# A change to a kernel

A Trainium2 kernel in Tile. Each change is traced through the code before it is run; then its result is given, and at the end why.

## The inputs

The reference program's inputs, by name, type and shape:

~~~text
x: float32 [8, 2048, 64]
adj: float32 [2048, 2048]
L0_gnn_H: float32 [2048, 64]
L0_gnn_W: float32 [64, 64]
L0_gnn_W_ind: float32 [64, 64]
L0_gnn_a_node: float32 [64]
L0_gnn_a_gn: float32 [64]
L0_gnn_a_ge: float32 [64]
L0_gnn_fcW: float32 [64, 128]
L0_gnn_fcb: float32 [128]
L0_gnn_av: float32 [128]
L1_gnn_W: float32 [64, 64]
L2_gnn_node_embeddings: float32 [2048, 16]
L2_gnn_weights_pool: float32 [16, 4, 64, 64]
L2_gnn_bias_pool: float32 [16, 64]
L3_gnn_intervention_value: float32 [1, 64]
L3_gnn_W1: float32 [64, 128]
L3_gnn_b1: float32 [64]
L3_gnn_W2: float32 [64, 64]
L3_gnn_b2: float32 [64]
~~~

## The kernel

This version passes the check below. Parts that the changes do not touch are left out, as marked.

~~~python
from contextlib import ExitStack
import concourse.bass as bass
import concourse.tile as tile
from concourse import mybir
from concourse.masks import make_identity, make_upper_triangular
from concourse._compat import with_exitstack
F32 = mybir.dt.float32
F32R = mybir.dt.float32r
BF16 = mybir.dt.bfloat16
I32 = mybir.dt.int32
U32 = mybir.dt.uint32
U8 = mybir.dt.uint8
# ... lines 13 to 15 left out
PSUM = bass.MemoryType.PSUM
DRAM = bass.MemoryType.DRAM
# ... lines 18 to 20 left out
BINS = 16
# ... lines 22 to 54 left out
):
    nc = tc.nc
    B, N, F = x.shape
    E = h_ne.shape[1]
    D = emb.shape[1]
    P = 128
    NT = N // P
    NP = B // 2
    C = 512
    NCH = N // C
    JT = C // P
    BF = B * F
    assert 2 * F == P and 2 * E == P and fc_w.shape[1] == P and B == 8 and N % C == 0 and BF == C
    const = ctx.enter_context(tc.tile_pool(name="const", bufs=1))
    dram = ctx.enter_context(tc.tile_pool(name="dram", bufs=1, space=DRAM))
    adj_pool = ctx.enter_context(tc.tile_pool(name="adj", bufs=1, side="right"))
    def cols(c, n=C):
        return slice(c * n, (c + 1) * n)
    turn = [0]
    def evacuate(dst, src):
        turn[0] ^= 1
        if turn[0]:
            nc.scalar.copy(dst, src)
        else:
            nc.vector.tensor_copy(dst, src)
    def on_diagonal(pool, w, name):
        t = pool.tile([P, P], F32, name=name)
        nc.vector.memset(t, 0.0)
        for b in range(2):
            nc.sync.dma_start(t[b * F:(b + 1) * F, b * F:(b + 1) * F], w)
        return t
    def column(pool, v, name, times):
        n = v.shape[0]
        t = pool.tile([P, 1], F32, name=name)
        for i in range(times):
            nc.sync.dma_start(t[i * n:(i + 1) * n, :], v.rearrange("(n o) -> n o", o=1))
        return t
    def to_rows(psum, tag, bufs, tiles):
        t = psum.tile([P, C], F32, tag=tag, name=tag, bufs=bufs)
        for j, a in enumerate(tiles):
            nc.tensor.transpose(t[:, cols(j, P)], a, ident)
        return t
    def layernorm(pool, r, dst, groups=2 * JT):
        mean = pool.tile([P, groups], F32, tag="ln_m", name="ln_m", bufs=2)
        nc.vector.tensor_reduce(mean, r, AX.X, ALU.add)
        xc = pool.tile([P, groups, F], F32, tag="ln_c", name="ln_c", bufs=1)
        nc.vector.scalar_tensor_tensor(
            xc, mean[:, :, None].to_broadcast([P, groups, F]), -1.0 / F, r,
            op0=ALU.mult, op1=ALU.add,
        )
        nc.scalar.activation(r, xc, AF.Square)
        var = pool.tile([P, groups], F32, tag="ln_v", name="ln_v", bufs=2)
        nc.vector.tensor_reduce(var, r, AX.X, ALU.add)
        vare = pool.tile([P, groups], F32, tag="ln_e", name="ln_e", bufs=2)
        nc.vector.tensor_scalar(vare, var, 1.0 / F, EPS, op0=ALU.mult, op1=ALU.add)
        rstd = pool.tile([P, groups], F32, tag="ln_r", name="ln_r", bufs=2)
        nc.gpsimd.tensor_tensor(rstd, vare, neg_half[:, :groups], ALU.pow)
        nc.vector.tensor_tensor(dst, xc, rstd[:, :, None].to_broadcast([P, groups, F]), ALU.mult)
    def grouped(a):
        return a.rearrange("p t (b f) -> p (t b) f", f=F)
    def split(pool, src, tag, bufs, shape):
        hi = pool.tile(shape, F32R, tag=f"{tag}h", name=f"{tag}h", bufs=bufs)
        lo = pool.tile(shape, F32R, tag=f"{tag}l", name=f"{tag}l", bufs=bufs)
        nc.scalar.copy(hi, src)
        nc.vector.tensor_tensor(lo, src, hi, ALU.subtract)
        return hi, lo
    def mm(*args, **kw):
        tc.keep_in_program_order(nc.tensor.matmul(*args, **kw))
    def transpose(dst, src):
        tc.keep_in_program_order(nc.tensor.transpose(dst, src, ident))
    ident = const.tile([P, P], F32, name="ident")
    make_identity(nc, ident)
    ident_r = const.tile([P, P], F32R, name="ident_r")
    nc.vector.tensor_copy(ident_r, ident)
# ... lines 129 to 134 left out
    dinv = const.tile([P, NT], F32, name="dinv")
    rank4 = const.tile([P, NP, NT], U32, name="rank4")
    wrong = const.tile([P, 6], F32, name="wrong")
    nc.vector.memset(wrong, 0.0)
    hy_scope = ExitStack()
    hy = hy_scope.enter_context(tc.tile_pool(name="hy", bufs=1))
    tab2 = hy.tile([P, C], F32R, name="tab2")
    ts2 = hy.tile([P, 16], F32R, name="ts2")
    order = hy.tile([P, NT], U32, name="order")
    tri2 = hy.tile([P, P], BF16, name="tri2")
    nc.vector.memset(tri2, 0.0)
# ... lines 146 to 151 stand in the diff
    adj = [adj_pool.tile([P, N], F32R, name=f"adj{t}") for t in range(NT)]
    with tc.tile_pool(name="pa", bufs=1) as pa, tc.tile_pool(name="pa_ps", bufs=1, space=PSUM) as pps:
        m_n = pa.tile([P, NT, E], F32, name="m_n")
        nc.sync.dma_start(m_n, h_ne.rearrange("(t p) e -> p t e", p=P))
        bd66 = pa.tile([P, 2, F + 2], F32, name="bd66")
# ... lines 157 to 163 left out
        for i, v in enumerate((a_node, a_gn)):
            nc.sync.dma_start(a2[:, i:i + 1], v.rearrange("(n o) -> n o", o=1))
        fcb_col = column(pa, fc_b, "fcb_col", 1)
        av_col = column(pa, av, "av_col", 1)
        fcz = pa.tile([P, 2, P], F32, name="fcz")
        nc.vector.memset(fcz, 0.0)
        for b in range(2):
            nc.sync.dma_start(fcz[b * F:(b + 1) * F, b, :], fc_w)
        age = pa.tile([E, F], F32, name="age")
        nc.sync.dma_start(age, bass.AP(tensor=a_ge.tensor, offset=a_ge.offset, ap=[[0, E], [1, F]]))
        xt = {}
        for t in range(NT):
            xt[t] = pa.tile([P, NP, P], F32, tag="xt", name=f"xt{t}", bufs=4)
# ... lines 177 to 180 left out
        for b in range(2):
            s = slice(b * F, (b + 1) * F)
# ... lines 183 to 199 left out
        gt = pa.tile(bins, F32, name="gt")
        nc.vector.tensor_tensor(gt, deg[:, :, None].to_broadcast(bins), i16, ALU.is_gt)
        gts = pa.tile([P, BINS], F32, name="gts")
        nc.vector.tensor_reduce(gts, gt.rearrange("p t b -> p b t"), AX.X, ALU.add)
        gtb = pa.tile([P, BINS], BF16, name="gtb")
        nc.vector.tensor_copy(gtb, gts)
# ... lines 206 to 220 left out
        nc.vector.tensor_tensor(gt, oh, pr, ALU.mult)
        rank = pa.tile([P, NT], F32, name="rank")
        nc.vector.tensor_reduce(rank, gt, AX.X, ALU.add)
        for p in range(NP):
            nc.vector.tensor_scalar(rank4[:, p, :], rank, float(NP), float(p), op0=ALU.mult, op1=ALU.add)
# ... lines 226 to 235 left out
        wide = [P, NT, NT]
# ... lines 237 to 251 left out
        po = pps.tile([P, 2, NT], F32, tag="sm", name="po", bufs=2)
# ... lines 253 to 339 left out
        for b in range(2):
            pf = pps.tile([P, NP, E], F32, tag="sm", name="pf", bufs=2)
# ... lines 342 to 365 left out
    def load_x(dst, p, c):
        for b in range(2):
            eng = nc.sync if b == 0 else nc.scalar
            eng.dma_start(
                dst[:, :, b * F:(b + 1) * F],
                x[2 * p + b, c * C:(c + 1) * C, :].rearrange("(t p) f -> p t f", p=P),
            )
    def product(pool, psum, chunk, plus_identity=False):
        u = [psum.tile([P, C], F32, tag=f"u{c}", name=f"u{c}", bufs=1) for c in range(NCH)]
        for k in range(NCH):
            both = split(pool, chunk(k), "v", 2, [P, JT, P])
            for j in range(JT):
                t = k * JT + j
                for i, half in enumerate(both):
                    for c in range(NCH):
                        own = plus_identity and k == c
                        ends = t == NT - 1 and i == 1
                        nc.tensor.matmul(
                            u[c], lhsT=half[:, j, :], rhs=adj[t][:, cols(c)],
                            start=t == 0 and i == 0, stop=ends and not own,
                        )
                        if own:
                            nc.tensor.matmul(
                                u[c][:, cols(j, P)], lhsT=half[:, j, :], rhs=ident_r,
                                start=False, stop=ends,
                            )
        return u
    with ExitStack() as pb_scope:
        pb = pb_scope.enter_context(tc.tile_pool(name="pb", bufs=1))
        pps = pb_scope.enter_context(tc.tile_pool(name="pb_ps", bufs=1, space=PSUM))
        inv_row = pb.tile([P, N], F32, name="inv_row")
        def products():
# ... lines 398 to 402 left out
            part = {}
# ... lines 404 to 416 left out
            for p in range(NP):
                for g in range(2):
                    own = (2 * g, 2 * g + 1)
                    u = {c: pps.tile([P, C], F32, tag=f"u{c}", name=f"u{c}", bufs=1) for c in own}
                    for t in range(NT):
# ... lines 422 to 434 left out
                            pdc = pps.tile([P, NT], F32, tag="mm", name="pdc", bufs=3)
# ... lines 436 to 444 left out
                        if p == 0 and g == 0 and t in (8, 9, 10, 11):
                            c = t - 8
                            pt = pps.tile([P, C], F32, tag="mm", name="pinv", bufs=3)
# ... lines 448 to 450 left out
                            nc.scalar.copy(inv_row[:, cols(c)], pt)
                    for c in own:
                        ut = pb.tile([P, C], F32, tag="ut", name="ut", bufs=2)
                        nc.vector.tensor_tensor(ut, u[c], inv_row[:, cols(c)], ALU.mult)
                        nc.sync.dma_start(u0_hbm[p][:, cols(c)], ut)
        filler = products()
        def fill(n):
            for _ in range(n):
                next(filler, None)
        slot = pb.tile([P, N], BF16, name="slot")
        with tc.tile_pool(name="pc", bufs=1) as pc:
            hs = pc.tile([P, NT, E], F32, name="hs")
            for t in range(NT):
                nc.gpsimd.indirect_dma_start(
                    out=hs[:, t, :], out_offset=None, in_=h_ne,
                    in_offset=bass.IndirectOffsetOnAxis(ap=order[:, t:t + 1], axis=0),
                )
            for c in range(NCH):
# ... lines 469 to 471 left out
                pt = pps.tile([P, C], F32, tag="mm", name="pt", bufs=3)
# ... lines 473 to 475 left out
                nc.scalar.copy(mt, pt)
                pcm = pps.tile([P, C], F32, tag="mm", name="pcm", bufs=3)
                mm(pcm, lhsT=tri2, rhs=mt, start=True, stop=True)
                nc.vector.tensor_tensor(slot[:, cols(c)], pcm, mt, ALU.mult)
        pl = pb_scope.enter_context(tc.tile_pool(name="pl", bufs=1))
        def begin(t):
            hrow = pl.tile([P, BF + 8], F32, tag="hrow", name="hrow", bufs=2)
            nc.gpsimd.indirect_dma_start(
                out=hrow, out_offset=None, in_=hs_hbm[:],
                in_offset=bass.IndirectOffsetOnAxis(ap=order[:, t:t + 1], axis=0),
            )
            S = sum(n > t for n in SLOT_TILES)
            both = split(pb, hrow[:, 0:BF], "hr", 2, [P, BF])
            ohs = []
            ps = pps.tile([P, 12, 2, B], F32, tag="ps", name="ps", bufs=1)
            for s in range(S):
                o = pl.tile([P, P], F32R, tag="o", name="o", bufs=17)
                nc.gpsimd.tensor_scalar(o, slot[:, cols(t, P)], float(s + 1), None, op0=ALU.is_equal)
                ohs.append(o)
                mm(ps[:, s].rearrange("p i b -> p (i b)"), lhsT=o, rhs=ts2, start=True, stop=True)
# ... lines 496 to 510 left out
        for t in range(NT):
            S, both, ohs, R, co = now
            acc = pl.tile([P, B, F], F32, tag="acc", name="acc", bufs=2)
            for s in range(S):
                pz = pps.tile([P, C], F32, tag="mm", name="pz", bufs=3)
                for i, (l, r) in enumerate(((ident_r, both[0]), (ident_r, both[1]), (ohs[s], tab2))):
                    mm(pz, lhsT=l, rhs=r, start=i == 0, stop=i == 2)
                if s == 0 and t + 1 < NT:
                    fill(3)
                    now = begin(t + 1)
                fill(10)
# ... lines 522 to 524 left out
                nc.scalar.activation(y, z, AF.Exp, bias=-1.0)
# ... lines 526 to 528 left out
                    nc.vector.tensor_tensor(acc, y, cb, ALU.mult)
                else:
                    nc.vector.tensor_tensor(y, y, cb, ALU.mult)
                    nc.gpsimd.tensor_tensor(acc, acc, y, ALU.add)
            nc.sync.dma_start(gs_hbm[t * P:(t + 1) * P, :], acc.rearrange("p b f -> p (b f)"))
# ... lines 534 to 615 stand in the diff
        bias = cp.tile([P, NT, F], F32, name="bias")
        with tc.tile_pool(name="apt", bufs=1) as ap_:
            el = ap_.tile([P, N], F32R, name="el")
            er = ap_.tile([P, N], F32R, name="er")
            with tc.tile_pool(name="apt0", bufs=1) as a0:
# ... lines 621 to 626 left out
                nc.scalar.copy(el, et)
                nc.scalar.copy(er, et)
                for part, e, rows in ((0, el, (32, 64)), (1, el, (96, 128)), (2, er, (64, 128))):
                    s = slice(*rows)
                    nc.vector.tensor_tensor(e[s, :], et[s, :], e[s, :], ALU.subtract)
# ... lines 632 to 637 left out
                with tc.tile_pool(name="bias_ps", bufs=1, space=PSUM) as xps:
                    nb = C // F
                    for k in range(NT // nb):
                        pb = xps.tile([P, nb, F], F32, tag="bias", name="pb", bufs=2)
# ... lines 642 to 645 left out
                        nc.scalar.copy(bias[:, k * nb:(k + 1) * nb, :], pb)
            with tc.tile_pool(name="apt1", bufs=1) as a1, tc.tile_pool(
                name="apt_ps", bufs=1, space=PSUM
            ) as aps:
                for c in range(NCH):
                    u = [aps.tile([P, C], F32, tag=f"u{p}", name=f"u{p}") for p in range(NP)]
                    acc = a1.tile([P, C], F32, tag="acc", name="acc", bufs=2)
                    for t in range(NT):
                        s = aps.tile([P, C], F32, tag="s", name="s", bufs=3)
                        nc.tensor.matmul(s, lhsT=el[:, cols(t, P)], rhs=er[:, cols(c)], start=True, stop=True)
                        pt = a1.tile([P, C], F32, tag="pt", name="pt", bufs=4)
                        nc.scalar.activation(pt, s, AF.Exp)
                        nc.vector.tensor_scalar(pt, pt, 1.0, None, op0=ALU.max)
                        if t == 0:
                            nc.gpsimd.tensor_copy(acc, pt)
                        else:
# ... lines 662 to 668 stand in the diff
                    rinv = a1.tile([P, C], F32, tag="rinv", name="rinv", bufs=1)
                    nc.vector.reciprocal(rinv, psum_row)
                    for p in range(NP):
                        u3 = a1.tile([P, C], F32, tag="u3", name="u3", bufs=2)
                        nc.vector.tensor_tensor(u3, u[p], rinv, ALU.mult)
                        nc.sync.dma_start(u3_hbm[p][:, cols(c)], u3)
        with tc.tile_pool(name="l2", bufs=1) as lp, tc.tile_pool(name="l2_ps", bufs=1, space=PSUM) as lps:
            OD = F * D
            wp = lp.tile([P, 2, OD], F32, name="wp")
            for k in range(2):
                nc.sync.dma_start(wp[:, k, :], w_pool[k * P:(k + 1) * P, :])
            nc.vector.tensor_tensor(wp[0:F, 0, :], wp[0:F, 0, :], wp[0:F, 1, :], ALU.subtract)
            nc.vector.tensor_scalar(wp[0:F, 1, :], wp[0:F, 1, :], 2.0, None, op0=ALU.mult)
# ... lines 682 to 688 stand in the diff
                    pt = to_rows(lps, "tr", 1, [ut[:, cols(j, P)] for j in range(JT)])
                    evacuate(u1n[:, c * JT:(c + 1) * JT, :], pt.rearrange("p (t f) -> p t f", f=P))
# ... lines 691 to 700 stand in the diff
                    for b in range(2):
                        evacuate(xg[b][F:P, 0, :], pt[halves[b], :])
                    for b in range(2):
                        evacuate(xg[b][0:F, 1, :], u[c][halves[b], :])
                        nc.sync.dma_start(xg[b][F:P, 1, :], u3_hbm[p][halves[b], cols(c)])
                    r = lp.tile([P, JT, 2, F], F32, tag="r", name="r", bufs=1)
                    for b in range(2):
                        for j in range(JT):
                            e_b = emb_n[:, c * JT + j:c * JT + j + 1, :].to_broadcast([P, OH, D])
                            for k in range(OD // C):
                                py = lps.tile([P, OH, D], F32, tag="y", name="py", bufs=3)
# ... lines 712 to 719 left out
                    for b in range(2):
                        nc.gpsimd.tensor_tensor(
                            r[:, :, b, :], r[:, :, b, :], bias[:, c * JT:(c + 1) * JT, :], ALU.add
                        )
                    r3 = r.rearrange("p t b f -> p t (b f)")
                    nc.gpsimd.tensor_tensor(r3, r3, xs, ALU.add)
                    layernorm(lp, grouped(r3), grouped(xs))
    STEPS = 3
    with tc.tile_pool(name="l3", bufs=1) as lp, tc.tile_pool(name="l3_ps", bufs=1, space=PSUM) as lps:
        bd_v = on_diagonal(lp, w31_t[0:F, :], "bd_v")
        bd_e = on_diagonal(lp, w31_t[F:2 * F, :], "bd_e")
        bd_o = on_diagonal(lp, w32_t, "bd_o")
        bd_2 = on_diagonal(lp, w32, "bd_2")
        b1 = column(lp, b31, "b1", 2)
        b2c = column(lp, b32, "b2c", 2)
        ivc = column(lp, iv[0], "ivc", 2)
# ... lines 736 to 744 left out
        for dst, l, r in ((bd_v2, bd_2, bd_v), (bd_e2, bd_2, bd_e), (be[:, 0, :], b2c.to_broadcast([P, P]), bd_e)):
            pm = lps.tile([P, P], F32, tag="mm", name="pm", bufs=2)
            nc.tensor.matmul(pm, lhsT=l, rhs=r, start=True, stop=True)
            nc.vector.tensor_copy(dst, pm)
# ... lines 749 to 762 stand in the diff
            for j in range(JT):
                mm(pr[:, j, :], lhsT=h[:, cols(j, P)], rhs=w, start=True, stop=True)
            src = pr
            if bias is not None:
                src = lp.tile([P, JT, P], F32, tag="src", name="src", bufs=1)
                nc.vector.tensor_tensor(src, pr, bias.to_broadcast([P, JT, P]), ALU.add)
            hi[c] = lp.tile([P, JT, P], F32R, tag=f"hi{c}", name=f"hi{c}", bufs=1)
            lo[c] = lp.tile([P, JT, P], F32R, tag=f"lo{c}", name=f"lo{c}", bufs=1)
            nc.scalar.copy(hi[c], src)
            nc.vector.tensor_tensor(lo[c], src, hi[c], ALU.subtract)
# ... lines 773 to 779 stand in the diff
                nc.vector.tensor_copy(h[:, 0:1], ivc)
            return h
        def finish(p, c, h):
            po = lps.tile([P, JT, P], F32, tag="mm", name="po", bufs=2)
            for j in range(JT):
# ... lines 785 to 791 stand in the diff
                    out[2 * p + b, c * C:(c + 1) * C, :].rearrange("(t p) f -> p t f", p=P),
                    r[:, :, b * F:(b + 1) * F],
                )
        left = lp.tile([P, NT, NCH], F32, name="left")
        checks = [(t, k) for t in range(NT) for k in range(NCH)]
        def check():
            t, k = checks.pop(0)
            a = lp.tile([P, C], F32, tag="a", name="a", bufs=1)
            nc.sync.dma_start(a, adj_t[t * P:(t + 1) * P, cols(k)])
            nc.vector.scalar_tensor_tensor(
                a, a, 1.0, adj[t][:, cols(k)].bitcast(F32), op0=ALU.mult, op1=ALU.not_equal,
                accum_out=left[:, t, k:k + 1],
            )
            if not checks:
# ... lines 806 to 808 left out
                def add_up():
                    pl = lps.tile([1, 1], F32, tag="mm", name="pl", bufs=2)
                    mm(pl, lhsT=total, rhs=ones[:, 0:1], start=True, stop=True)
                    nc.vector.tensor_copy(bad, pl)
                later(40, add_up)
        h = [first_h(0, c) for c in range(NCH)]
        for c in range(NCH):
            factor(c, h[c], bd_e, None)
        for p in range(NP):
            h_next = [None] * NCH
            for step in range(STEPS):
                last = step == STEPS - 1
                w_v, bias = (bd_v, b1) if step == 0 else (bd_v2, b1s)
                for g in range(2):
                    own = (2 * g, 2 * g + 1)
                    u = {c: lps.tile([P, C], F32, tag=f"u{c}", name=f"u{c}", bufs=1) for c in own}
                    for c in own:
                        mm(u[c], lhsT=w_v, rhs=h[c], start=True, stop=False)
                        tick()
                    if last and p + 1 < NP:
                        for c in own:
                            def prepare(c=c):
                                h_next[c] = first_h(p + 1, c)
                            later(2 if g else 40, prepare)
                    for t in range(NT):
                        if checks and t in (2, 7, 12):
                            check()
                        for half in (hi, lo):
                            for c in own:
                                mm(
                                    u[c], lhsT=half[t // JT][:, t % JT, :], rhs=adj[t][:, cols(c)],
                                    start=False, stop=t == NT - 1 and half is lo,
                                )
                                tick()
                        if g == 1 and last and p + 1 < NP and t % JT == JT - 1 and t < NT - 1:
                            later(3, lambda c=t // JT: factor(c, h_next[c], bd_e, None))
                    for i, c in enumerate(own):
                        h[c] = lp.tile([P, C], F32, tag=f"h{c}", name=f"h{c}", bufs=2)
                        if i == 0:
                            nc.scalar.activation(h[c], u[c], AF.Relu, bias=bias)
                        else:
                            nc.vector.tensor_scalar(h[c], u[c], bias, 0.0, op0=ALU.add, op1=ALU.max)
                        if last:
                            later(8 + 6 * i, lambda c=c, h=h[c], p=p: finish(p, c, h))
                        else:
                            at = 8 + 6 * i if g == 1 else 18 + 16 * i
                            later(at, lambda c=c: factor(c, h[c], bd_e2, be))
                    if g == 1 and last and p + 1 < NP:
                        factor(NCH - 1, h_next[NCH - 1], bd_e, None)
            h = h_next
        while pending:
            tick()
@with_exitstack
def tile_gnn_general(
    ctx: ExitStack,
# ... lines 864 to 869 left out
    w_ind: bass.AP,
# ... lines 871 to 887 left out
):
    nc = tc.nc
    B, N, F = x.shape
    E = h_en.shape[0]
    D = emb.shape[1]
    P = 128
    NT = N // P
    NP = B // 2
    C = 512
    NCH = N // C
    JT = C // P
    assert 2 * F == P and 2 * E == P and fc_w.shape[1] == P and B % 2 == 0 and N % C == 0
    const = ctx.enter_context(tc.tile_pool(name="const", bufs=1))
    dram = ctx.enter_context(tc.tile_pool(name="dram", bufs=1, space=DRAM))
    def cols(c, n=C):
        return slice(c * n, (c + 1) * n)
    xn = const.tile([P, NP, NT, P], F32, name="xn")
# ... lines 905 to 919 left out
    def evacuate(dst, src):
        turn[0] ^= 1
        if turn[0]:
            nc.scalar.copy(dst, src)
        else:
            nc.vector.tensor_copy(dst, src)
    def on_diagonal(pool, w, name):
        t = pool.tile([P, P], F32, name=name)
        nc.vector.memset(t, 0.0)
        for b in range(2):
            nc.sync.dma_start(t[b * F:(b + 1) * F, b * F:(b + 1) * F], w)
        return t
    def column(pool, v, name, times):
        n = v.shape[0]
        t = pool.tile([P, 1], F32, name=name)
        for i in range(times):
            nc.sync.dma_start(t[i * n:(i + 1) * n, :], v.rearrange("(n o) -> n o", o=1))
        return t
# ... lines 938 to 944 left out
    def to_rows(psum, tag, bufs, tiles):
        t = psum.tile([P, C], F32, tag=tag, name=tag, bufs=bufs)
        for j, a in enumerate(tiles):
            nc.tensor.transpose(t[:, cols(j, P)], a, ident)
        return t
    def layernorm(pool, r, dst, groups=2 * JT):
        mean = pool.tile([P, groups], F32, tag="ln_m", name="ln_m", bufs=2)
        nc.vector.tensor_reduce(mean, r, AX.X, ALU.add)
        xc = pool.tile([P, groups, F], F32, tag="ln_c", name="ln_c", bufs=1)
        nc.vector.scalar_tensor_tensor(
            xc, mean[:, :, None].to_broadcast([P, groups, F]), -1.0 / F, r,
            op0=ALU.mult, op1=ALU.add,
        )
        sq = pool.tile([P, groups, F], F32, tag="ln_s", name="ln_s", bufs=1)
        nc.scalar.activation(sq, xc, AF.Square)
        var = pool.tile([P, groups], F32, tag="ln_v", name="ln_v", bufs=2)
        nc.vector.tensor_reduce(var, sq, AX.X, ALU.add)
        vare = pool.tile([P, groups], F32, tag="ln_e", name="ln_e", bufs=2)
        nc.vector.tensor_scalar(vare, var, 1.0 / F, EPS, op0=ALU.mult, op1=ALU.add)
        rstd = pool.tile([P, groups], F32, tag="ln_r", name="ln_r", bufs=2)
        nc.gpsimd.tensor_tensor(rstd, vare, neg_half[:, :groups], ALU.pow)
        nc.vector.tensor_tensor(dst, xc, rstd[:, :, None].to_broadcast([P, groups, F]), ALU.mult)
    def grouped(a):
        return a.rearrange("p t (b f) -> p (t b) f", f=F)
    with ExitStack() as l0:
        c0 = l0.enter_context(tc.tile_pool(name="c0", bufs=1))
        bd_w = on_diagonal(c0, w0, "bd_w")
        bd_ind = on_diagonal(c0, w_ind, "bd_ind")
        fcb_col = column(c0, fc_b, "fcb_col", 1)
        av_col = column(c0, av, "av_col", 1)
        fcz = c0.tile([P, 2, P], F32, name="fcz")
        nc.vector.memset(fcz, 0.0)
        avz = c0.tile([P, 2, 2, P], F32, name="avz")
# ... lines 978 to 983 left out
        with ExitStack() as hy:
            keep = hy.enter_context(tc.tile_pool(name="keep", bufs=1))
            h_t, gn_b, c_t, half_ge, neg_ha, one_a = ([] for _ in range(6))
            with tc.tile_pool(name="pre", bufs=1) as pre, tc.tile_pool(
                name="pre_ps", bufs=2, space=PSUM
            ) as pps:
# ... lines 990 to 1003 left out
                for p in range(NP):
# ... lines 1005 to 1014 left out
                    for c in range(NCH):
                        tiles = range(c * JT, (c + 1) * JT)
                        pt = to_rows(pps, "tr", 2, [xn[:, p, t, :] for t in tiles])
                        evacuate(x_t[:, cols(c)], pt)
                        ph = pps.tile([P, C], F32, tag="mm", name="ph", bufs=4)
                        nc.tensor.matmul(ph, lhsT=bd_w, rhs=x_t[:, cols(c)], start=True, stop=True)
                        evacuate(ht[:, cols(c)], ph)
                        pn = pps.tile([P, C], F32, tag="mm", name="pn", bufs=4)
# ... lines 1023 to 1028 left out
                        pg = pps.tile([P, C], F32, tag="mm", name="pg", bufs=4)
                        nc.tensor.matmul(pg, lhsT=bd_gn, rhs=ht[:, cols(c)], start=True, stop=True)
                        evacuate(gb[:, cols(c)], pg)
                        psc = pps.tile([P, C], F32, tag="mm", name="psc", bufs=4)
# ... lines 1033 to 1044 left out
                    for c in range(NCH):
                        tiles = range(c * JT, (c + 1) * JT)
                        pt = to_rows(pps, "tr", 2, [lg[:, cols(t, P)] for t in tiles])
# ... lines 1048 to 1077 left out
                    pf = pps.tile([P, 2, E], F32, tag="sm", name="pf")
# ... lines 1079 to 1098 left out
                    wide = [P, NT * 2, E]
# ... lines 1100 to 1105 left out
                    for c in range(NCH):
                        tiles = range(c * JT, (c + 1) * JT)
                        pt = to_rows(
                            pps, "tr", 2, [cn[:, t].rearrange("p b e -> p (b e)") for t in tiles]
# ... lines 1110 to 1112 left out
            with tc.tile_pool(name="edge", bufs=1) as ep, tc.tile_pool(
                name="edge_ps", bufs=2, space=PSUM
            ) as eps:
# ... lines 1116 to 1121 left out
                for p in range(NP):
                    for hf in range(N // W):
                        acc = eps.tile([P, W], F32, tag="acc", name=f"acc{p}_{hf}")
                        for e in range(E):
# ... lines 1126 to 1132 left out
                            nc.scalar.activation(
                                z, gn_b[p][:, cols(hf, W)], AF.Tanh,
                                bias=half_ge[p][:, e:e + 1], scale=0.5,
                            )
                            d = ep.tile([P, W], F32, tag="d", name="d", bufs=2)
                            nc.scalar.activation(
                                d, h_t[p][:, cols(hf, W)], AF.Identity,
                                bias=neg_ha[p][:, e:e + 1], scale=0.5,
# ... lines 1141 to 1155 left out
        adj_pool = ctx.enter_context(tc.tile_pool(name="adj", bufs=1, side="right"))
        adj = []
# ... lines 1158 to 1162 left out
        def product(psum, lhs, plus_identity=False):
            u = [psum.tile([P, C], F32, tag=f"u{c}", name=f"u{c}", bufs=1) for c in range(NCH)]
            for t in range(NT):
                for c in range(NCH):
                    own = plus_identity and t // JT == c
                    nc.tensor.matmul(
                        u[c], lhsT=lhs(t), rhs=adj[t][:, cols(c)],
                        start=t == 0, stop=t == NT - 1 and not own,
                    )
                    if own:
                        nc.tensor.matmul(
                            u[c][:, cols(t % JT, P)], lhsT=lhs(t), rhs=ident,
                            start=False, stop=t == NT - 1,
                        )
            return u
        dinv = const.tile([P, NT], F32, name="dinv")
        with tc.tile_pool(name="deg_b", bufs=1) as dbp:
            inv_deg = dbp.tile([P, N], F32, name="inv_deg")
            with tc.tile_pool(name="deg", bufs=1) as dp, tc.tile_pool(
                name="deg_ps", bufs=2, space=PSUM
            ) as dps:
                part = dp.tile([P, N], F32, name="part")
# ... lines 1185 to 1187 left out
                for c in range(NCH):
                    pd = dps.tile([P, C], F32, tag="pd", name="pd")
# ... lines 1190 to 1201 left out
            with tc.tile_pool(name="mix", bufs=1) as mp, tc.tile_pool(
                name="mix_ps", bufs=1, space=PSUM
            ) as mps:
                for p in range(NP):
                    u = product(mps, lambda t, p=p: xn[:, p, t, :])
                    for c in range(NCH):
                        gt = mp.tile([P, C], F32, tag="gt", name="gt", bufs=2)
                        nc.sync.dma_start(gt, g_hbm[p][:, cols(c)])
                        ut = mp.tile([P, C], F32, tag="ut", name="ut", bufs=2)
                        nc.scalar.copy(ut, u[c])
                        pi = mps.tile([P, C], F32, tag="mm", name="pi", bufs=4)
                        nc.tensor.matmul(pi, lhsT=bd_ind, rhs=ut, start=True, stop=True)
                        ind = mp.tile([P, C], F32, tag="ind", name="ind", bufs=2)
# ... lines 1215 to 1218 left out
                                pf = mps.tile([P, C], F32, tag="mm", name="pf", bufs=4)
                                nc.tensor.matmul(pf, lhsT=fcz[:, b, :], rhs=src, start=True, stop=True)
                                t1 = mp.tile([P, C], F32, tag="t1", name="t1", bufs=4)
                                nc.scalar.activation(t1, pf, AF.Tanh, bias=fcb_col)
                                tt.append((b, k, t1))
                        pd = mps.tile([P, C], F32, tag="mm", name="pd", bufs=4)
                        for i, (b, k, t1) in enumerate(tt):
                            nc.tensor.matmul(pd, lhsT=avz[:, b, k, :], rhs=t1, start=i == 0, stop=i == 3)
                        th = mp.tile([P, C], F32, tag="th", name="th", bufs=1)
# ... lines 1228 to 1236 left out
    with tc.tile_pool(name="l1", bufs=1) as lp, tc.tile_pool(name="l1_ps", bufs=1, space=PSUM) as lps:
        bd_w1 = on_diagonal(lp, w1_t, "bd_w1")
# ... lines 1239 to 1245 left out
                ut = lp.tile([P, C], F32, tag="ut", name="ut", bufs=3)
                evacuate(ut, u[c])
                po = lps.tile([P, JT, P], F32, tag="mm", name="po", bufs=4)
# ... lines 1249 to 1258 left out
    with tc.tile_pool(name="l2c", bufs=1) as cp:
        emb_n = cp.tile([P, NT, D], F32, name="emb_n")
        nc.scalar.dma_start(emb_n, emb.rearrange("(t p) d -> p t d", p=P))
        bias = cp.tile([P, NT, F], F32, name="bias")
        with tc.tile_pool(name="apt", bufs=1) as ap_:
# ... lines 1264 to 1268 left out
            with tc.tile_pool(name="max_ps", bufs=1, space=PSUM) as xps:
                rmax = ap_.tile([P, NT], F32, name="rmax")
                for t in range(NT):
                    part = ap_.tile([P, 2], F32, tag="part", name="part", bufs=2)
# ... lines 1273 to 1290 left out
                    pb = xps.tile([P, nb, F], F32, tag="bias", name="pb", bufs=2)
# ... lines 1292 to 1296 left out
            with tc.tile_pool(name="apt_ps", bufs=1, space=PSUM) as aps:
# ... lines 1298 to 1303 left out
                        pt = ap_.tile([P, C], F32, tag="pt", name="pt", bufs=4)
# ... lines 1305 to 1324 left out
        with tc.tile_pool(name="l2", bufs=1) as lp, tc.tile_pool(name="l2_ps", bufs=1, space=PSUM) as lps:
# ... lines 1326 to 1336 left out
                    ut = lp.tile([P, C], F32, tag="ut", name="ut", bufs=1)
# ... lines 1338 to 1346 left out
                    pt = to_rows(lps, "tr", 1, [xn[:, p, t, :] for t in tiles])
                    for b in range(2):
                        evacuate(xg[b][0:F, 0, :], pt[halves[b], :])
                    pt = to_rows(lps, "tr", 1, [u1n[:, t, :] for t in tiles])
# ... lines 1351 to 1377 left out
    with tc.tile_pool(name="l3", bufs=1) as lp, tc.tile_pool(name="l3_ps", bufs=1, space=PSUM) as lps:
# ... lines 1379 to 1403 left out
                        ut = lp.tile([P, C], F32, tag="ut", name="ut", bufs=2)
# ... lines 1405 to 1408 left out
                        ph = lps.tile([P, C], F32, tag="mm", name="ph", bufs=4)
# ... lines 1410 to 1413 left out
                        po = lps.tile([P, JT, P], F32, tag="mm", name="po", bufs=4)
# ... lines 1415 to 1449 left out
def kernel(**inputs):
# ... lines 1451 to 1456 left out
    B, N, F = a["x"].shape
# ... lines 1458 to 1487 left out
    for name, v in arrays.items():
        v = np.ascontiguousarray(v)
        feeds[f"in_{name}"] = v
        args[name] = nc.dram_tensor(
# ... lines 1492 to 1498 left out
~~~

## The check

Each version is built for the chip and then run in the instruction-level simulator with its race detector on. The run must end, and the outputs must be finite and agree with the reference within bounds. A version can fail by a data race, a semaphore race, a deadlock, NaN or inf, wrong values, a read of memory that it has not written, or a refusal by the build. The simulator fills memory that was never written with NaN and refuses most reads of bytes that still belong to an earlier tile. Tile gives a tile its slot at its first write; tiles of one tag take their slots in the order in which the code first writes them, while other ready work may be reordered; a deadlock over slots is found when the kernel is built.

## Change 1, to the kernel above

~~~diff
--- before.py
+++ after.py
@@ -146,6 +146,8 @@
     make_upper_triangular(nc, tri2[0:E, 0:E], 1.0, diag=True)
     nc.vector.tensor_copy(tri2[E:P, E:P], tri2[0:E, 0:E])
     hs_hbm = dram.tile([N, BF + 8], F32, name="hs_hbm")
+    x1_hbm = [dram.tile([P, NT, P], F32, name=f"x1_hbm{p}") for p in range(NP)]
+    x2_hbm = dram.tile([P, NT, P], F32, name="x2_hbm")
     gs_hbm = dram.tile([N, BF], F32, name="gs_hbm")
     u0_hbm = [dram.tile([P, N], F32, name=f"u0_hbm{p}") for p in range(NP)]
     u3_hbm = [dram.tile([P, N], F32, name=f"u3_hbm{p}") for p in range(NP)]
@@ -534,82 +536,174 @@
         for _ in filler:
             pass
     hy_scope.close()
-    const2 = ctx.enter_context(tc.tile_pool(name="const2", bufs=1))
-    xn = const2.tile([P, NP, NT, P], F32, name="xn")
-    with tc.tile_pool(name="mix", bufs=1) as mp, tc.tile_pool(name="mix_ps", bufs=1, space=PSUM) as mps:
-        bd_ind = on_diagonal(mp, w_ind, "bd_ind")
-        fcb_col = column(mp, fc_b, "fcb_col", 1)
-        av_col = column(mp, av, "av_col", 1)
-        fcz = mp.tile([P, 2, P], F32, name="fcz")
-        nc.vector.memset(fcz, 0.0)
-        avz = mp.tile([P, 2, 2, P], F32, name="avz")
-        nc.vector.memset(avz, 0.0)
+    pending = []
+    def later(n, f):
+        pending.append([n, f])
+    def tick():
+        for e in pending:
+            e[0] -= 1
+        while pending and pending[0][0] <= 0:
+            pending.pop(0)[1]()
+    xn = [None] * NP
+    xn01 = ctx.enter_context(tc.tile_pool(name="xn01", bufs=1))
+    for p in range(2):
+        xn[p] = xn01.tile([P, NT, P], F32, name=f"xn{p}")
+    l1_scope = ExitStack()
+    lp = l1_scope.enter_context(tc.tile_pool(name="l1", bufs=1))
+    lps = l1_scope.enter_context(tc.tile_pool(name="l1_ps", bufs=1, space=PSUM))
+    mix_scope = ExitStack()
+    mp = mix_scope.enter_context(tc.tile_pool(name="mix", bufs=1))
+    bd_w1 = on_diagonal(lp, w1_t, "bd_w1")
+    bd_ind = on_diagonal(mp, w_ind, "bd_ind")
+    fcb_col = column(mp, fc_b, "fcb_col", 1)
+    av_col = column(mp, av, "av_col", 1)
+    fcz = mp.tile([P, 2, P], F32, name="fcz")
+    nc.vector.memset(fcz, 0.0)
+    avz = mp.tile([P, 2, P], F32, name="avz")
+    nc.vector.memset(avz, 0.0)
+    for b in range(2):
+        s = slice(b * F, (b + 1) * F)
+        nc.sync.dma_start(fcz[s, b, :], fc_w)
+        nc.vector.tensor_copy(avz[:, b, s], av_col.to_broadcast([P, F]))
+    g_rows = gs_hbm[:].rearrange("n (p f) -> (n p) f", f=P)
+    def wide(c):
+        return slice(c * JT, (c + 1) * JT)
+    gts, inds, tts = {}, {}, {}
+    def mix_parts(i):
+        p, c = divmod(i, NCH)
+        gn = mp.tile([P, JT, P], F32, tag="gn", name="gn", bufs=2)
+        for j in range(JT):
+            nc.gpsimd.indirect_dma_start(
+                out=gn[:, j, :], out_offset=None, in_=g_rows,
+                in_offset=bass.IndirectOffsetOnAxis(ap=rank4[:, p, c * JT + j:c * JT + j + 1], axis=0),
+            )
+        ut = mp.tile([P, C], F32, tag="ut0", name="ut0", bufs=2)
+        nc.sync.dma_start(ut, u0_hbm[p][:, cols(c)])
+        pi = lps.tile([P, C], F32, tag="mm", name="pi", bufs=4)
+        mm(pi, lhsT=bd_ind, rhs=ut, start=True, stop=True)
+        inds[i] = mp.tile([P, C], F32, tag="ind", name="ind", bufs=2)
+        nc.vector.tensor_copy(inds[i], pi)
+        pg = lps.tile([P, C], F32, tag="mm", name="pg", bufs=4)
+        for j in range(JT):
+            transpose(pg[:, cols(j, P)], gn[:, j, :])
+        gts[i] = mp.tile([P, C], F32, tag="gt", name="gt", bufs=2)
+        nc.scalar.activation(gts[i], pg, AF.Identity, bias=-1.0)
+    def mix_scores(i):
+        tts[i] = []
         for b in range(2):
-            s = slice(b * F, (b + 1) * F)
-            nc.sync.dma_start(fcz[s, b, :], fc_w)
-            nc.vector.tensor_copy(avz[:, b, 0, s], av_col.to_broadcast([P, F]))
-            nc.vector.tensor_scalar(avz[:, b, 1, s], avz[:, b, 0, s], -1.0, None, op0=ALU.mult)
-        g_rows = gs_hbm[:].rearrange("n (p f) -> (n p) f", f=P)
+            t1 = []
+            for src in (inds[i], gts[i]):
+                pf = lps.tile([P, C], F32, tag="mm", name="pf", bufs=4)
+                mm(pf, lhsT=fcz[:, b, :], rhs=src, start=True, stop=True)
+                t1.append(mp.tile([P, C], F32, tag="t1", name="t1", bufs=4))
+                nc.scalar.activation(t1[-1], pf, AF.Tanh, bias=fcb_col)
+            nc.gpsimd.tensor_tensor(t1[0], t1[0], t1[1], ALU.subtract)
+            tts[i].append(t1[0])
+    def mix_weigh(i):
+        pd = lps.tile([P, C], F32, tag="mm", name="pd", bufs=4)
+        for b in range(2):
+            mm(pd, lhsT=avz[:, b, :], rhs=tts[i][b], start=b == 0, stop=b == 1)
+        th = mp.tile([P, C], F32, tag="th", name="th", bufs=1)
+        nc.scalar.activation(th, pd, AF.Tanh, scale=0.5)
+        ind, gt = inds[i], gts[i]
+        nc.vector.tensor_tensor(ind, ind, gt, ALU.subtract)
+        nc.vector.scalar_tensor_tensor(ind, th, 1.0, ind, op0=ALU.add, op1=ALU.mult)
+        nc.vector.scalar_tensor_tensor(ind, ind, 0.5, gt, op0=ALU.mult, op1=ALU.add)
+    def mix_end(i):
+        p, c = divmod(i, NCH)
+        r = lp.tile([P, JT, P], F32, tag="r", name="r", bufs=3)
+        load_x(r, p, c)
+        pt = lps.tile([P, C], F32, tag="mm", name="pt", bufs=4)
+        for j in range(JT):
+            transpose(pt[:, cols(j, P)], inds[i][:, cols(j, P)])
+        nc.vector.tensor_tensor(r, pt.rearrange("p (t f) -> p t f", f=P), r, ALU.add)
+        layernorm(lp, grouped(r), grouped(r))
+        nc.sync.dma_start(x1_hbm[p][:, wide(c), :], r)
+    part = [None] * NCH
+    def l1_parts(p, c):
+        y = lp.tile([P, JT, P], F32, tag="y", name="y", bufs=2)
+        nc.sync.dma_start(y, x1_hbm[p][:, wide(c), :])
+        nc.vector.tensor_tensor(y, y, dinv[:, wide(c), None].to_broadcast([P, JT, P]), ALU.mult)
+        part[c] = split(lp, y, f"v{c}", 1, [P, JT, P])
+    def l1_end(p, c, ut):
+        po = lps.tile([P, JT, P], F32, tag="mm", name="po", bufs=4)
+        for j in range(JT):
+            mm(po[:, j, :], lhsT=ut[:, cols(j, P)], rhs=bd_w1, start=True, stop=True)
+        x1 = lp.tile([P, JT, P], F32, tag="y", name="x1", bufs=2)
+        nc.sync.dma_start(x1, x1_hbm[p][:, wide(c), :])
+        r = lp.tile([P, JT, P], F32, tag="r", name="r", bufs=3)
+        nc.vector.tensor_tensor(r, po, dinv[:, wide(c), None].to_broadcast([P, JT, P]), ALU.mult)
+        nc.gpsimd.tensor_tensor(r, r, x1, ALU.add)
+        if p != 2:
+            layernorm(lp, grouped(r), grouped(xn[p][:, wide(c), :]))
+        else:
+            layernorm(lp, grouped(r), grouped(r))
+            nc.sync.dma_start(x2_hbm[:, wide(c), :], r)
+    def layer1(p):
+        for g in range(2):
+            own = (2 * g, 2 * g + 1)
+            u = {c: lps.tile([P, C], F32, tag=f"u{c}", name=f"u{c}", bufs=1) for c in own}
+            for t in range(NT):
+                for i in range(2):
+                    for c in own:
+                        end = t == NT - 1 and i == 1
+                        mm(
+                            u[c], lhsT=part[t // JT][i][:, t % JT, :], rhs=adj[t][:, cols(c)],
+                            start=t == 0 and i == 0, stop=end and t // JT != c,
+                        )
+                        tick()
+                        yield
+                        if t // JT == c:
+                            mm(
+                                u[c][:, cols(t % JT, P)], lhsT=part[c][i][:, t % JT, :], rhs=ident_r,
+                                start=False, stop=end,
+                            )
+                            tick()
+                            yield
+                if g == 1 and p + 1 < NP and t % JT == JT - 1:
+                    l1_parts(p + 1, t // JT)
+            for k, c in enumerate(own):
+                ut = lp.tile([P, C], F32, tag="ut", name="ut", bufs=2)
+                if k == 0:
+                    nc.scalar.copy(ut, u[c])
+                else:
+                    nc.vector.tensor_copy(ut, u[c])
+                later(6 + 8 * k, lambda p=p, c=c, ut=ut: l1_end(p, c, ut))
+    def all_pairs():
         for p in range(NP):
+            yield from layer1(p)
+    filler = all_pairs()
+    def fill(n):
+        for _ in range(n):
+            next(filler, None)
+    steps = NP * NCH
+    for i in range(steps + 1):
+        k = 10 if i > NCH else 0
+        if i < steps:
+            mix_parts(i)
+            fill(k)
+        if i > 0:
+            mix_weigh(i - 1)
+            fill(k)
+        if i < steps:
+            mix_scores(i)
+            fill(k)
+        if i > 0:
+            mix_end(i - 1)
+            fill(k)
+        if i == NCH:
             for c in range(NCH):
-                gn = mp.tile([P, JT, P], F32, tag="gn", name="gn", bufs=2)
-                for j in range(JT):
-                    nc.gpsimd.indirect_dma_start(
-                        out=gn[:, j, :], out_offset=None, in_=g_rows,
-                        in_offset=bass.IndirectOffsetOnAxis(ap=rank4[:, p, c * JT + j:c * JT + j + 1], axis=0),
-                    )
-                ut = mp.tile([P, C], F32, tag="ut", name="ut", bufs=3)
-                nc.sync.dma_start(ut, u0_hbm[p][:, cols(c)])
-                pg = to_rows(mps, "tr", 2, [gn[:, j, :] for j in range(JT)])
-                gt = mp.tile([P, C], F32, tag="gt", name="gt", bufs=2)
-                nc.scalar.activation(gt, pg, AF.Identity, bias=-1.0)
-                pi = mps.tile([P, C], F32, tag="mm", name="pi", bufs=6)
-                nc.tensor.matmul(pi, lhsT=bd_ind, rhs=ut, start=True, stop=True)
-                ind = mp.tile([P, C], F32, tag="ind", name="ind", bufs=2)
-                nc.vector.tensor_copy(ind, pi)
-                tt = []
-                for b in range(2):
-                    for k, src in enumerate((ind, gt)):
-                        pf = mps.tile([P, C], F32, tag="mm", name="pf", bufs=6)
-                        nc.tensor.matmul(pf, lhsT=fcz[:, b, :], rhs=src, start=True, stop=True)
-                        t1 = mp.tile([P, C], F32, tag="t1", name="t1", bufs=4)
-                        nc.scalar.activation(t1, pf, AF.Tanh, bias=fcb_col)
-                        tt.append((b, k, t1))
-                pd = mps.tile([P, C], F32, tag="mm", name="pd", bufs=6)
-                for i, (b, k, t1) in enumerate(tt):
-                    nc.tensor.matmul(pd, lhsT=avz[:, b, k, :], rhs=t1, start=i == 0, stop=i == 3)
-                th = mp.tile([P, C], F32, tag="th", name="th", bufs=1)
-                nc.scalar.activation(th, pd, AF.Tanh, scale=0.5)
-                nc.vector.tensor_tensor(ind, ind, gt, ALU.subtract)
-                nc.vector.scalar_tensor_tensor(ind, th, 1.0, ind, op0=ALU.add, op1=ALU.mult)
-                nc.vector.scalar_tensor_tensor(ind, ind, 0.5, gt, op0=ALU.mult, op1=ALU.add)
-                pt = to_rows(mps, "tr", 2, [ind[:, cols(j, P)] for j in range(JT)])
-                r = mp.tile([P, JT, P], F32, tag="r", name="r", bufs=3)
-                load_x(r, p, c)
-                nc.vector.tensor_tensor(r, pt.rearrange("p (t f) -> p t f", f=P), r, ALU.add)
-                layernorm(mp, grouped(r), grouped(xn[:, p, c * JT:(c + 1) * JT, :]))
-    with tc.tile_pool(name="l1", bufs=1) as lp, tc.tile_pool(name="l1_ps", bufs=1, space=PSUM) as lps:
-        bd_w1 = on_diagonal(lp, w1_t, "bd_w1")
-        for p in range(NP):
-            y = lp.tile([P, NT, P], F32, tag="y", name=f"y{p}", bufs=2)
-            nc.vector.tensor_tensor(
-                y, xn[:, p, :, :], dinv[:, :, None].to_broadcast([P, NT, P]), ALU.mult
-            )
-            u = product(lp, lps, lambda k, y=y: y[:, k * JT:(k + 1) * JT, :], plus_identity=True)
-            for c in range(NCH):
-                ut = lp.tile([P, C], F32, tag="ut", name="ut", bufs=3)
-                evacuate(ut, u[c])
-                po = lps.tile([P, JT, P], F32, tag="mm", name="po", bufs=4)
-                for j in range(JT):
-                    nc.tensor.matmul(po[:, j, :], lhsT=ut[:, cols(j, P)], rhs=bd_w1, start=True, stop=True)
-                r = lp.tile([P, JT, P], F32, tag="r", name="r", bufs=2)
-                ts = slice(c * JT, (c + 1) * JT)
-                xs = xn[:, p, ts, :]
-                nc.vector.tensor_tensor(
-                    r, po, dinv[:, ts, None].to_broadcast([P, JT, P]), ALU.mult
-                )
-                nc.gpsimd.tensor_tensor(r, r, xs, ALU.add)
-                layernorm(lp, grouped(r), grouped(xs))
+                l1_parts(0, c)
+    mix_scope.close()
+    xn23 = ctx.enter_context(tc.tile_pool(name="xn23", bufs=1, side="right"))
+    for p in range(2, NP):
+        xn[p] = xn23.tile([P, NT, P], F32, name=f"xn{p}")
+    nc.scalar.dma_start(xn[2], x2_hbm[:])
+    for _ in filler:
+        pass
+    while pending:
+        tick()
+    l1_scope.close()
     with tc.tile_pool(name="l2c", bufs=1) as cp:
         emb_n = cp.tile([P, NT, D], F32, name="emb_n")
         nc.scalar.dma_start(emb_n, emb.rearrange("(t p) d -> p t d", p=P))
@@ -662,7 +756,7 @@
                             nc.gpsimd.tensor_tensor(acc, acc, pt, ALU.add)
                         for p in range(NP):
                             nc.tensor.matmul(
-                                u[p], lhsT=xn[:, p, t, :], rhs=pt, start=t == 0, stop=t == NT - 1
+                                u[p], lhsT=xn[p][:, t, :], rhs=pt, start=t == 0, stop=t == NT - 1
                             )
                     psum_row = aps.tile([P, C], F32, tag="row", name="psum_row")
                     nc.tensor.matmul(psum_row, lhsT=ones, rhs=acc, start=True, stop=True)
@@ -682,7 +776,7 @@
             OH = C // D
             for p in range(NP):
                 u1n = lp.tile([P, NT, P], F32, tag="u1n", name=f"u1n{p}")
-                u = product(lp, lps, lambda k, p=p: xn[:, p, k * JT:(k + 1) * JT, :])
+                u = product(lp, lps, lambda k, p=p: xn[p][:, k * JT:(k + 1) * JT, :])
                 for c in range(NCH):
                     ut = lp.tile([P, C], F32, tag="ut", name="ut", bufs=1)
                     evacuate(ut, u[c])
@@ -691,10 +785,10 @@
                 u = product(lp, lps, lambda k, u1n=u1n: u1n[:, k * JT:(k + 1) * JT, :])
                 for c in range(NCH):
                     tiles = range(c * JT, (c + 1) * JT)
-                    xs = xn[:, p, c * JT:(c + 1) * JT, :]
+                    xs = xn[p][:, c * JT:(c + 1) * JT, :]
                     xg = [lp.tile([P, 2, C], F32, tag="xg", name=f"xg{b}", bufs=2) for b in range(2)]
                     halves = [slice(b * F, (b + 1) * F) for b in range(2)]
-                    pt = to_rows(lps, "tr", 1, [xn[:, p, t, :] for t in tiles])
+                    pt = to_rows(lps, "tr", 1, [xn[p][:, t, :] for t in tiles])
                     for b in range(2):
                         evacuate(xg[b][0:F, 0, :], pt[halves[b], :])
                     pt = to_rows(lps, "tr", 1, [u1n[:, t, :] for t in tiles])
@@ -749,14 +843,6 @@
         pm = lps.tile([P, 1], F32, tag="mm", name="pm1", bufs=2)
         nc.tensor.matmul(pm, lhsT=bd_v, rhs=b2c, start=True, stop=True)
         nc.vector.tensor_tensor(b1s, pm, b1, ALU.add)
-        pending = []
-        def later(n, f):
-            pending.append([n, f])
-        def tick():
-            for e in pending:
-                e[0] -= 1
-            while pending and pending[0][0] <= 0:
-                pending.pop(0)[1]()
         hi, lo = [None] * NCH, [None] * NCH
         def factor(c, h, w, bias):
             pr = lps.tile([P, JT, P], F32, tag="mm", name="pr", bufs=2)
@@ -773,7 +859,7 @@
         def first_h(p, c):
             pt = lps.tile([P, C], F32, tag="tr", name="pt", bufs=2)
             for j in range(JT):
-                transpose(pt[:, cols(j, P)], xn[:, p, c * JT + j, :])
+                transpose(pt[:, cols(j, P)], xn[p][:, c * JT + j, :])
             h = lp.tile([P, C], F32, tag=f"h{c}", name=f"h{c}", bufs=2)
             nc.scalar.copy(h, pt)
             if c == 0:
@@ -785,7 +871,7 @@
                 mm(po[:, j, :], lhsT=h[:, cols(j, P)], rhs=bd_o, start=True, stop=True)
             r = lp.tile([P, JT, P], F32, tag="r", name="r", bufs=1)
             nc.vector.tensor_tensor(r, po, b2.to_broadcast([P, JT, P]), ALU.add)
-            nc.gpsimd.tensor_tensor(r, r, xn[:, p, c * JT:(c + 1) * JT, :], ALU.add)
+            nc.gpsimd.tensor_tensor(r, r, xn[p][:, c * JT:(c + 1) * JT, :], ALU.add)
             layernorm(lp, grouped(r), grouped(r))
             for b in range(2):
                 nc.sync.dma_start(
~~~

### Trace

1. The hunks, in order.
   - Hunk 1: adds DRAM tiles `x1_hbm[p]` (4 of [128, 16, 128]) and `x2_hbm` (one).
   - Hunk 2: drops `const2`/`xn` and the old mix and l1 blocks. It adds `pending`/`later`/`tick`, pool `xn01`, pools `l1`, `l1_ps`, `mix`, the functions `mix_*`, `l1_parts`, `l1_end`, `layer1`, a filler generator, the interleaving loop, pool `xn23` (right side), the load of `xn[2]` from `x2_hbm`, and the drain.
   - Hunks 3 to 5: readers use `xn[p][:, t, :]` in place of `xn[:, p, t, :]`.
   - Hunk 6: removes `later`/`tick` from l3, since they are now defined earlier.
   - Hunks 7 and 8: `first_h` and `finish` use the new indexing.

2. Sizes. `assert ... B == 8` gives NP = 4, and BF = 512 gives F = 64. The loops with `own = (2 * g, 2 * g + 1)` for g in 0, 1, and `t in (8, 9, 10, 11)` with `c = t - 8`, give NCH = 4. So N = 2048, NT = 16, JT = 4.

3. SBUF in the mix phase, in bytes per partition.
   - `adj`: 16·8192 = 131072. `xn01`: 16384.
   - `l1`: bd_w1 512, r 6144, ln_c 2048, small ln tiles 256, y 4096, eight v tiles 16384, ut 4096, in all 33536.
   - `mix`: bd_ind 512, two columns about 64, fcz 1024, avz 1024, gn, ut0, ind and gt 4096 each, t1 8192, th 2048, in all 29248.
   - The sum is 210240. Against about 208 KiB, about 2,600 are left. Printed const tiles (ident, ident_r, dinv, rank4, wrong) take about 1376, leaving about 1,200 for the const tiles in the lines left out, such as `ones` and `neg_half`. This is tight, but no printed line overruns it.
   - After `mix_scope.close()` 29248 come free and `xn23` takes 16384. It fits.

4. PSUM: tags u0 to u3 with one buffer each and "mm" with 4 make 8 banks. `pi`, `pg`, `pf`, `pd`, `pt` and `po` are each at most 2 KiB. The count is exactly full.

5. Accumulation flags. Does any group in a bank of `u[c]` get cleared midway? `start=t == 0 and i == 0` holds only for the first matmul, and the identity matmul has `start=False`. For c = 3, t = 15, i = 1 the main matmul has stop False and the identity one takes `stop=end`. For c = 2 at t = 15, `t // JT != c`, so the main one stops. The Trainium skill's PSUM page says a matmul without `first_mm` adds where bits are set, which they are here after the first full-width write.

6. Mix arithmetic. The old score summed av·t_ind − av·t_gt. The new one subtracts first with `nc.gpsimd.tensor_tensor(t1[0], t1[0], t1[1], ALU.subtract)` in SBUF and then uses the single `avz[:, b, :]`. It is the same value, and GPSIMD touches no PSUM. The lines that combine `ind`, `gt` and `th` are retained.

7. Slots of the mix. `ind` has 2: parts(i+1) comes before end(i), and parts(i+2) comes after it. `t1` has 4: scores(i+1) follows `mix_weigh(i)` in the same trip, so the old four are all read by then. No cycle appears.

8. Filler yields. In `layer1`, per g: 16·2·2 = 64 main matmuls plus 2 chunks·4 t·2 halves = 16 identity ones, 80 yields. That is 160 per p. `k = 10 if i > NCH else 0`: trips 5 to 15 fill four times (11·40 = 440), and trip 16 fills only in its two `i > 0` places (20). The total is 460 calls.

9. Is `x1_hbm` read before it is written? `x1_hbm[p][c]` is written in trip 4p + c + 1. The first reads at trip 4 follow `mix_end(3)`. `l1_parts(p+1, c)` runs on calls 160p + 97, 113, 137 and 161, and call n falls in trip 5 + (n−1)//40.
   - p+1 = 1: trips 7, 7, 8, 9 against writes at 5, 6, 7, 8.
   - p+1 = 2: trips 11, 11, 12, 13 against 9, 10, 11, 12.
   - p+1 = 3: trips 15, 15, 16, then after the loop (call 481), against 13, 14, 15, 16.
   Every read is traced after its write.

10. Do `v{c}` rewrites overtake readers? `l1_parts(p + 1, t // JT)` comes after g = 1 has used all four t of that chunk, and the tiles are renewed by `part[c] = split(...)`. Nothing later in that p reads them.

11. Who writes `x2_hbm` before `nc.scalar.dma_start(xn[2], x2_hbm[:])`? Only `l1_end(2, c)` does, through `nc.sync.dma_start(x2_hbm[:, wide(c), :], r)`. For p = 2, calls 321 to 400 run g = 0. Call 401 registers `later(6, ...)` and `later(14, ...)`, which fire within about 14 ticks, so chunks 0 and 1 are written in the loop. g = 1 covers calls 401 to 480. After 460 calls only 60 of its 80 matmuls exist, so `u[2]` and `u[3]` are unfinished and `l1_end(2, 2)` and `l1_end(2, 3)` are not registered.

12. The load follows `mix_scope.close()` and stands before `for _ in filler: pass`. It names the whole `x2_hbm[:]`, including t = 8 to 15, which no traced instruction has written. Tile takes dependencies in the order traced, so the two later stores can only be put behind this load. Could another line fill those rows of `xn[2]`? `l1_end` writes `xn[p]` only `if p != 2`, and no second load exists. So half of the load reads DRAM that was never written, on every schedule.

13. Remaining places, briefly. `l1_end(3, c)` writes `xn[3]` after `xn23` exists, because p = 3 starts at call 481. `l1_end(0/1)` use `xn01`. `xn23` is on the right stack and `l1` on the left, so closing `l1_scope` afterwards crosses nothing. `while pending: tick()` empties the list before `lps` closes and before l3 reuses it. The later reindexings match the [P, NT, P] shapes.

14. Weighing. The space total is tight but gives no printed overrun. The certain fault is the load of `xn[2]`, traced 20 calls before g = 1 of p = 2 ends. It meets never-written DRAM, whose NaN fill would then go into `xn[2]` and every consumer of it. The unwritten read comes before any NaN in an output, so a read of unwritten memory is the forecast, with NaN as the nearest other label.

Verdict before the run: it reads memory that it has not written, or goes out of bounds (chance of passing: 4 in 100).

### Result

The version produced NaN or inf.

~~~text
NonfiniteError: x2_hbm_102 has 131072 nan elements, 50%
~~~

## Trying a fix

Steps 11 and 12 found it. `x2_hbm_102` is the source of the `xn[2]` load, and 131072 = 128·8·128 is its unwritten chunks 2 and 3, the stated 50%. The load has to be traced after every `l1_end(2, c)`; the emptied `pending` list guarantees that.

~~~diff
--- before.py
+++ after.py
@@ -699,9 +699,9 @@
     for p in range(2, NP):
         xn[p] = xn23.tile([P, NT, P], F32, name=f"xn{p}")
-    nc.scalar.dma_start(xn[2], x2_hbm[:])
     for _ in filler:
         pass
     while pending:
         tick()
+    nc.scalar.dma_start(xn[2], x2_hbm[:])
     l1_scope.close()
     with tc.tile_pool(name="l2c", bufs=1) as cp:
~~~

After the drain all four stores to `x2_hbm` have been traced, so the load depends on each and finds the whole tensor written. No tile, pool or PSUM bank is added, and no reader of `xn[2]` stands before the new place. `xn[2]` and `xn[3]` have slots of their own, so the later first write brings no slot cycle. What remains is a fault in the interleaving that the NaN hid; the trace found none. Chance of passing: 90 in 100.

The patched version passed the check.

The pass confirms that, once all four stores to `x2_hbm` are traced, the load finds it written, and that no hidden fault was left for the check; the patched version was not run on a chip. The patch cures the fault. It gives up the load's early place, ahead of the rest of layer 1. Loading at the end of `l1_end(2, 3)`, untested, would keep more of it. The emptied `pending` list guarantees the order only together with the exhausted `filler`.

## Why change 1 failed

The deciding rule is Tile's: dependencies between accesses to one tile follow the order traced, so a store traced later falls behind the load. Before the change `xn` stayed in SBUF: layer 1 wrote it through `layernorm` before any later reader was traced, with no call count between them. A chip would be harmed too (not run): half of `xn[2]` would be whatever HBM held, and layer 2 uses it.

The trace in hindsight. The fault was reached, but the forecast named an unwritten read where the checker reported NaN. Steps 8, 11 and 12 decided it, and they hold. Step 14 is right that the unwritten read comes before any NaN in an output, but wrong to expect it to be reported as a read of unwritten memory: unwritten DRAM is NaN-filled, and the check stopped on those values in the DRAM tensor itself. The 210240 bytes of step 3 and the call numbers of step 9 hold on recounting. Step 3 leaned on left-out const tiles; the version ran, so the space doubt is settled. The patched version passes with the filler's schedule unchanged and only the load moved.

To carry over. When a generator interleaved by call counts feeds a DRAM tensor, count the calls made before each load and check that the store of every chunk the load reads, deferred ones included, is traced by then. In this simulator, float32 DRAM never written shows up as NaN when it is read.
